# A change to a kernel

A Trainium2 kernel in raw Bass for eight cores. Each change is traced through the code before it is run; then its result is given, and at the end why.

## The inputs

From the reference program:

~~~python
kernel_name = 'mk_seq_preln_d2_jaxref_1024_8b3606'
~~~

The reference program's inputs, by name, type and shape, before any split over the cores:

~~~text
L0_attn_x: float32 [8, 2048, 1024]
L0_attn_Wq: float32 [1024, 1024]
L0_attn_bq: float32 [1024]
L0_attn_Wk: float32 [1024, 1024]
L0_attn_bk: float32 [1024]
L0_attn_Wv: float32 [1024, 1024]
L0_attn_bv: float32 [1024]
L0_attn_Wo: float32 [1024, 1024]
L0_attn_bo: float32 [1024]
L0_attn_decay_params: float32 [16, 2]
L0_attn_mix_weights: float32 [16, 2]
L0_ffn_weight: float32 [1024, 1024]
L0_ffn_bias: float32 [1024]
L1_attn_Wq: float32 [1024, 1024]
L1_attn_bq: float32 [1024]
L1_attn_Wk: float32 [1024, 1024]
L1_attn_bk: float32 [1024]
L1_attn_Wv: float32 [1024, 1024]
L1_attn_bv: float32 [1024]
L1_attn_Wo: float32 [1024, 1024]
L1_attn_bo: float32 [1024]
L1_attn_ln_gamma: float32 [1024]
L1_attn_ln_beta: float32 [1024]
L1_ffn_w_gate: float32 [2816, 1024]
L1_ffn_w_up: float32 [2816, 1024]
L1_ffn_w_down: float32 [1024, 2816]
~~~

## The kernel

This version passes the check below. Parts that the changes do not touch are left out, as marked.

~~~python
import numpy as np
import ml_dtypes
from contextlib import ExitStack
import concourse.bass as bass
import concourse.mybir as mybir
from concourse.bass_utils import run_bass_kernel_spmd
F32 = mybir.dt.float32
BF16 = mybir.dt.bfloat16
F16 = mybir.dt.float16
AF = mybir.ActivationFunctionType
ALU = mybir.AluOpType
AX = mybir.AxisListType
BFNP = ml_dtypes.bfloat16
T = 2048
D = 1024
NT = T // 128
NC = D // 128
NH = 16
NHP = 8
LNEPS = 1e-5
NI = 22
I_DIM = 2816
SB_LOW, SB_END = 16512, 229344
WD_AT = SB_END - (NI * D + 2 * NC * I_DIM) * 2
class Space:
    def __init__(self, nc, prefix, at):
        self.nc, self.prefix, self.at = nc, prefix, at
    def __call__(self, name, shape, dtype):
        size = int(np.prod(shape[1:])) * mybir.dt.size(dtype)
        t = self.nc.alloc_sbuf_tensor_at(self.prefix + name, shape, dtype, offset=self.at)
        self.at += (size + 31) // 32 * 32
        assert self.at <= SB_END, (self.prefix + name, self.at)
        return t
class Tally:
    def __init__(self, nc, name):
        self.sem = nc.alloc_semaphore(name)
        self.n = 0
    def up(self):
        self.n += 1
        return 1
class Common:
    def __init__(self, nc):
# ... lines 43 to 57 left out
        self.qk_in = [[nc.alloc_semaphore(f"qk_weights_in{n}{i}") for i in range(2)] for n in range(2)]
        self.wo_in = [nc.alloc_semaphore(f"wo_in{i}") for i in range(2)]
        self.w_loaded = nc.alloc_semaphore("ffn_weights_in")
def layer_norm_stats(v, x, lst, c, bn, nbn, mean_var):
    for i in range(2):
        v.bn_stats(lst[:, c + 6 * i:c + 6 * i + 6], x[:, i * 512:(i + 1) * 512]).then_inc(bn, 1)
    v.wait_ge(bn, nbn)
    v.bn_aggr(lst[:, c + 12:c + 14], lst[:, c:c + 12]).then_inc(mean_var, 1)
FP8 = mybir.dt.float8e4
U16 = mybir.dt.uint16
ROUND = float(2 ** 22)
def block_scales(v, dv, xg, bm, nblk, qmax, eps):
    v.wait_ge(dv.sem, dv.n)
    v.tensor_reduce(bm[:, 0:nblk].unsqueeze(2), xg, AX.X, ALU.max,
                    apply_absolute_value=True).then_inc(dv.sem, dv.up())
    yield
    v.wait_ge(dv.sem, dv.n)
    v.tensor_scalar(bm[:, nblk:2 * nblk], bm[:, 0:nblk], 1.0 / qmax, eps,
                    ALU.mult, ALU.max).then_inc(dv.sem, dv.up())
    yield
    v.wait_ge(dv.sem, dv.n)
    v.reciprocal(bm[:, 2 * nblk:3 * nblk], bm[:, nblk:2 * nblk]).then_inc(dv.sem, dv.up())
    yield
def quant_fp6(v, dv, x_ap, out_ap, scr, nblk, done, blk=32):
    W = nblk * blk
# ... lines 83 to 99 left out
class Prep:
    def __init__(self, nc, nm, at, jobs, slab, quant, blk):
        sb = Space(nc, nm, at)
        self.units = [(w, s, c, s0, ww) for w, s, nch, width, ww in jobs
                      for c in range(nch) for s0 in range(0, width, ww)]
        self.quant, self.blk, self.i = quant, blk, 0
        self.scr = {k: sb(k, [128, slab], dt)
                    for k, dt in (("q8", FP8),)}
        self.scr["bm"] = sb("bm", [128, 3 * slab // blk], F32)
        self.wch = [sb(f"wch{i}", [128, slab], F32) for i in range(2)]
        self.wqb = [sb(f"wqb{i}", [128, slab], BF16) for i in range(2)]
        self.loaded = [nc.alloc_semaphore(f"{nm}loaded{i}") for i in range(2)]
        self.quantised = nc.alloc_semaphore(nm + "quantised")
        self.stored = [nc.alloc_semaphore(f"{nm}stored{i}") for i in range(2)]
    def load(self, sp, i):
        w, s, c, s0, ww = self.units[i]
        if i >= 2:
            sp.wait_ge(self.quantised, i - 1)
        sp.dma_start(out=self.wch[i % 2][:, 0:ww],
                     in_=w.ap()[c * 128:(c + 1) * 128, s0:s0 + ww]).then_inc(self.loaded[i % 2], 16)
    def sync_units(self, sp, a, b):
        if a == 0:
            self.load(sp, 0)
        for i in range(a, min(b, len(self.units))):
            if i + 1 < len(self.units):
                self.load(sp, i + 1)
            w, s, c, s0, ww = self.units[i]
            sp.wait_ge(self.quantised, i + 1)
            sp.dma_start(out=s.ap()[c * 128:(c + 1) * 128, s0:s0 + ww],
                         in_=self.wqb[i % 2][:, 0:ww]).then_inc(self.stored[i % 2], 16)
    def vector_units(self, v, dv, a, b):
        for i in range(a, min(b, len(self.units))):
            ww = self.units[i][4]
            v.wait_ge(self.loaded[i % 2], 16 * (i // 2 + 1))
            if i >= 1:
                v.wait_ge(self.quantised, i)
            if i >= 2:
                v.wait_ge(self.stored[i % 2], 16 * (i // 2))
            yield from self.quant(v, dv, self.wch[i % 2][:, 0:ww], self.wqb[i % 2][:, 0:ww], self.scr,
                                  ww // self.blk, self.quantised)
    def sync_end(self, sp):
        n = len(self.units)
        sp.wait_ge(self.stored[0], 16 * ((n + 1) // 2))
        sp.wait_ge(self.stored[1], 16 * (n // 2))
class Prep4:
    def __init__(self, nc, nm, at, jobs):
        sb = Space(nc, nm, at)
        self.units = [(w, s, c, s0, ww) for w, s, nch, width, ww in jobs
                      for c in range(nch) for s0 in range(0, width, ww)]
        self.y = [sb(f"y{i}", [128, 1024], F32) for i in range(2)]
        self.q = [sb(f"q{i}", [128, 1024], BF16) for i in range(2)]
        self.mag = [sb(f"mag{i}", [128, 1024], BF16) for i in range(2)]
        self.bm = [sb(f"bm{i}", [128, 192], F32) for i in range(2)]
        self.wch = [sb(f"wch{i}", [128, 1024], F32) for i in range(4)]
        self.wqb = [sb(f"wqb{i}", [128, 1024], BF16) for i in range(4)]
        self.loaded = [nc.alloc_semaphore(f"{nm}loaded{i}") for i in range(4)]
        self.stored = [nc.alloc_semaphore(f"{nm}stored{i}") for i in range(4)]
        self.step = [nc.alloc_semaphore(f"{nm}lane_steps{i}") for i in range(2)]
        self.quantised = nc.alloc_semaphore(nm + "quantised")
    def load(self, sp, i):
        w, s, c, s0, ww = self.units[i]
        if i >= 4:
            sp.wait_ge(self.quantised, i - 3)
        sp.dma_start(out=self.wch[i % 4][:, 0:ww],
                     in_=w.ap()[c * 128:(c + 1) * 128, s0:s0 + ww]).then_inc(self.loaded[i % 4], 16)
    def sync_units(self, sp):
        n = len(self.units)
        for i in range(3):
            self.load(sp, i)
        for i in range(n):
            if i + 3 < n:
                self.load(sp, i + 3)
            w, s, c, s0, ww = self.units[i]
            sp.wait_ge(self.quantised, i + 1)
            sp.dma_start(out=s.ap()[c * 128:(c + 1) * 128, s0:s0 + ww],
                         in_=self.wqb[i % 4][:, 0:ww]).then_inc(self.stored[i % 4], 16)
    def sync_end(self, sp):
        for b in range(4):
            sp.wait_ge(self.stored[b], 16 * len(range(b, len(self.units), 4)))
    def lane(self, v, lane):
        for u in range(lane, len(self.units), 2):
            ww = self.units[u][4]
            nb, k, sem = ww // 16, 7 * (u // 2), self.step[lane]
            y, q, mag, bm, x = self.y[lane], self.q[lane], self.mag[lane], self.bm[lane], self.wch[u % 4]
            xg = x[:, 0:ww].rearrange("p (n i) -> p n i", i=16)
            yg = y[:, 0:ww].rearrange("p (n i) -> p n i", i=16)
            v.wait_ge(self.loaded[u % 4], 16 * (u // 4 + 1))
            if u >= 2:
                v.wait_ge(self.quantised, u - 1)
            v.tensor_reduce(bm[:, 0:nb].unsqueeze(2), xg, AX.X, ALU.max, apply_absolute_value=True).then_inc(sem, 1)
            yield
            v.wait_ge(sem, k + 1)
            v.tensor_scalar(bm[:, 64:64 + nb], bm[:, 0:nb], 1.0 / 6.0, 1e-12, ALU.mult, ALU.max).then_inc(sem, 1)
            yield
            v.wait_ge(sem, k + 2)
            v.reciprocal(bm[:, 128:128 + nb], bm[:, 64:64 + nb]).then_inc(sem, 1)
            yield
            v.wait_ge(sem, k + 3)
            v.tensor_tensor(yg, xg, bm[:, 128:128 + nb].unsqueeze(2).broadcast_to([128, nb, 16]), ALU.mult).then_inc(sem, 1)
            yield
            v.wait_ge(sem, k + 4)
            v.tensor_scalar(mag.bitcast(U16)[:, 0:ww], y.bitcast(U16)[:, 1:2 * ww:2], 0x7F80, 0x0B40,
                            ALU.bitwise_and, ALU.bitwise_or).then_inc(sem, 1)
            yield
            v.wait_ge(sem, k + 5)
            v.scalar_tensor_tensor(out=y[:, 0:ww], in0=mag[:, 0:ww], scalar=1.5 * ROUND, in1=y[:, 0:ww],
                                   op0=ALU.max, op1=ALU.add).then_inc(sem, 1)
            yield
            v.wait_ge(sem, k + 6)
            v.scalar_tensor_tensor(out=q[:, 0:ww], in0=mag[:, 0:ww], scalar=1.5 * ROUND, in1=y[:, 0:ww],
                                   op0=ALU.max, op1=ALU.subtract).then_inc(sem, 1)
            yield
            v.wait_ge(sem, k + 7)
            if u >= 4:
                v.wait_ge(self.stored[u % 4], 16 * (u // 4))
            v.tensor_tensor(self.wqb[u % 4][:, 0:ww].rearrange("p (n i) -> p n i", i=16),
                            q[:, 0:ww].rearrange("p (n i) -> p n i", i=16),
                            bm[:, 64:64 + nb].unsqueeze(2).broadcast_to([128, nb, 16]), ALU.mult).then_inc(self.quantised, 1)
            yield
    def vector_units(self, v):
        lanes = [self.lane(v, 0), self.lane(v, 1)]
        for _ in range(8 * len(self.units) // 2):
            for steps in lanes:
                next(steps, None)
                yield
def advance(steps, n):
    for _ in range(n):
        next(steps, None)
def build_fused():
    nc = bass.Bass("TRN2", target_bir_lowering=False)
    x0 = nc.dram_tensor("x", [T, D], F32, kind="ExternalInput")
    y = nc.dram_tensor("y", [T, D], F32, kind="ExternalOutput")
    x2 = nc.dram_tensor("xs2", [T, D], F32, kind="Internal")
    x3 = nc.dram_tensor("xs3", [T, D], F32, kind="Internal")
    def attn_dram(layer, pre):
        d = {}
        for nm, shape in (("wqT", [D, D]), ("wkT", [D, D]), ("wvT", [D, D]),
                          ("woT", [D, D]), ("bq_pc", [128, NC]), ("bk_pc", [128, NC]),
                          ("bv_row", [1, D]), ("bo_row", [1, D])):
            d[nm] = nc.dram_tensor(pre + nm, shape, F32, kind="ExternalInput")
        if layer == 0:
            d["dpmix"] = nc.dram_tensor(pre + "dpmix", [NH, 4], F32, kind="ExternalInput")
            d["gtab"] = nc.dram_tensor(pre + "gtab", [NH, NG], F16, kind="Internal")
        else:
            d["gb"] = nc.dram_tensor(pre + "gb", [1, 2 * D], F32, kind="ExternalInput")
        return d
    dv = Tally(nc, "vector_steps")
    dA = attn_dram(0, "a0_")
    f0_w = nc.dram_tensor("f0_w", [D, D], F32, kind="ExternalInput")
    f0_b = nc.dram_tensor("f0_b_row", [1, D], F32, kind="ExternalInput")
    f0_stg = nc.dram_tensor("f0_stg", [D, D], BF16, kind="Internal")
    dC = attn_dram(1, "a1_")
    f1_wg = nc.dram_tensor("f1_wg", [I_DIM, D], F32, kind="ExternalInput")
    f1_wu = nc.dram_tensor("f1_wu", [I_DIM, D], F32, kind="ExternalInput")
    f1_wd = nc.dram_tensor("f1_wd", [D, I_DIM], F32, kind="ExternalInput")
    stg_g = nc.dram_tensor("f1_stg_g", [I_DIM, D], BF16, kind="Internal")
    stg_u = nc.dram_tensor("f1_stg_u", [I_DIM, D], BF16, kind="Internal")
    stg_d = nc.dram_tensor("f1_stg_dn", [D, I_DIM], BF16, kind="Internal")
    cm = Common(nc)
    prep = Prep(nc, "p0_", cm.wo_at, [(f0_w, f0_stg, NC, D, D)], D, quant_fp6, 32)
    heads(nc, dv, "a0_", 0, cm, dA, x0, prep)
    rows0(nc, cm, dA, dC, x0, x2, f0_stg, f0_b)
    prep = Prep4(nc, "p1_", SB_END - 42 * 1024, [(f1_wg, stg_g, NI, D, D), (f1_wu, stg_u, NI, D, D),
                                                 (f1_wd, stg_d, NC, I_DIM, 704)])
    heads(nc, dv, "a1_", 1, cm, dC, x2, prep)
    weights = rows1(nc, cm, dC, x2, x3, (stg_g, stg_u, stg_d))
    ffn1(nc, cm, x3, y, stg_d, weights)
    return nc
NSTEP = NHP * 64
NG = 2 * T - 1
PROJECT_AT = [(), (), (0,), (1,), (2, 3), (4,), (5,), (6, 7)]
GROUPS = [(1, 0), (0, 0), (1, 1), (1, 2), (1, 3), (0, 1), (0, 2), (0, 3)]
def heads(nc, dv, pre, layer, cm, dram, x_d, prep):
    ctx = ExitStack()
    sb = Space(nc, pre, cm.rest)
    def ps(name, shape, dtype=F32):
        return ctx.enter_context(nc.psum_tensor(pre + name, shape, dtype))
    def sem(name):
        return nc.alloc_semaphore(pre + name)
    LAG = 3 if layer == 0 else 2
    NE, NM = LAG + 2, 3
    attn, u_fm, v_all, wqk, eye, ones, epsb = cm.attn, cm.u_fm, cm.v_all, cm.wqk, cm.eye, cm.ones, cm.epsb
    bq, bk = sb("bq", [128, NC], F32), sb("bk", [128, NC], F32)
    qkb = [[sb(f"{n}b{i}", [128, T], BF16) for i in range(2)] for n in "qk"]
    ebf = [sb(f"ebf{i}", [128, 1024], BF16) for i in range(NE)]
    lsum, rec = sb("lsum", [128, 512], F32), sb("rec", [128, 512], F32)
    if layer == 0:
        lst = sb("lst", [128, 2 * 16], F32)
        msk = [sb(f"msk{i}", [128, 1024], F32) for i in range(NM)]
        emask = [sb(f"emask{i}", [128, 2 * 4096], F16) for i in range(2)]
        dm = sb("dm", [16, 8], F32)
        dist, gtmp = emask[1].bitcast(F32)[0:16, 0:NG], [msk[n][0:16, :] for n in range(2)]
        gtab = emask[0][0:16, 0:NG]
        a32 = attn.bitcast(F32)
        xt = [a32[:, i * D:(i + 1) * D] for i in range(2)] + [qkb[j][1].bitcast(F32)[:, 0:D] for j in range(2)]
        bvb = a32[:, 2 * D:3 * D]
        ubf = [attn[:, 6 * D + i * D:7 * D + i * D] for i in range(2)]
        wv = attn[:, 8 * D:16 * D]
        assert sb.at <= cm.wo_at
    psS = [ps("psS0", [128, 1024]), ps("psS1", [128, 1024])]
    pA, pB, pj = [ps("pA0", [128, 512]), ps("pA1", [128, 512])], ps("pB", [128, 512]), ps("pj", [128, 512])
    ptr = [pA[0].bitcast(BF16), pB.bitcast(BF16)]
    def pqk(i):
        return pA[1] if i == 1 else pj
    def projecting(g):
        if g < 24:
            return 2 + g // 4, range(2 * (g % 4), 2 * (g % 4) + 2)
        if g < NSTEP - 40:
            return 8 + (g - 24) // 8, PROJECT_AT[g % 8]
        return None, ()
    c_in = sem("consts_in")
    w_in = cm.qk_in[layer]
    qk, qe = sem("qk_projected"), sem("qk_copied")
    sc, ex, pvd = sem("scores"), sem("exps"), sem("pv_done")
    lnd, rc, at = sem("sums_log"), sem("recip"), sem("attn_written")
    if layer == 0:
        bv_in, wv_in, c_one, eye_in = sem("bv_in"), sem("wv_in"), sem("ones_set"), sem("eye_in")
        x_in = [sem(f"x_in{i}") for i in range(4)]
        bn, mv_s, ln_s, rstd_s, u_s = sem("bn"), sem("mean_var"), sem("ln_var"), sem("rstd"), sem("u_written")
        tr, cp = sem("transposed"), sem("u_fm_copied")
        vp, ve = sem("v_projected"), sem("v_copied")
        mk = sem("masked")
        dm_in, dist_in = sem("decays_in"), sem("dist_in")
        mix_v, mix_a = sem("mix_vector"), sem("mix_scalar")
        g_a, g_v, tab_out = sem("decay_exp"), sem("decay_summed"), sem("decays_out")
        em_in = [sem(f"emask_in{i}") for i in range(2)]
    def gpsimd_heads(g):
        if layer == 0:
            g.dma_start(out=wv.rearrange("p (c f) -> p c f", c=NC),
                        in_=dram["wvT"].ap().rearrange("(c p) f -> p c f", p=128)).then_inc(wv_in, 16)
        for hp in range(NHP):
            if hp == 2 and layer == 0:
                prep.sync_units(g, 0, len(prep.units))
                prep.sync_end(g)
                g.dma_start(out=cm.wo[0][:].rearrange("p (c f) -> p c f", c=NC),
                            in_=dram["woT"].ap().rearrange("(c p) f -> p c f", p=128)).then_inc(cm.wo_in[0], 16)
            if hp < 2 and layer == 1:
                continue
            if hp >= 2:
                g.wait_ge(qk, 8 * (hp - 1))
            for j, src in enumerate((dram["wqT"], dram["wkT"])):
                g.dma_start(out=wqk[hp % 2][:, j * D:(j + 1) * D].rearrange("p (c f) -> p c f", c=NC),
                            in_=src.ap().rearrange("(c p) f -> p c f", p=128)
                            [:, :, hp * 128:(hp + 1) * 128]).then_inc(w_in[hp % 2], 16)
        if layer == 1:
            g.wait_ge(qk, 8 * NHP)
            g.dma_start(out=cm.wo[1].rearrange("p (c f) -> p c f", c=NC),
                        in_=dram["woT"].ap().rearrange("(c p) f -> p c f", p=128)).then_inc(cm.wo_in[1], 16)
    def load_emask(sp, hp):
        if hp >= 2:
            sp.wait_ge(mk, 64 * (hp - 1))
        for h2 in range(2):
            h = 2 * hp + h2
            sp.dma_start(out=emask[hp % 2][:, h2 * 4096:h2 * 4096 + 3968],
                         in_=bass.AP(dram["gtab"], h * NG, [[1, 128], [1, 3968]])).then_inc(em_in[hp % 2], 16)
    def sync_heads(sp):
        def load_x(t):
            if t >= 4:
                sp.wait_ge(u_s, t - 3)
            sp.dma_start(out=xt[t % 4], in_=x_d.ap()[t * 128:(t + 1) * 128, :]).then_inc(x_in[t % 4], 16)
        if layer == 0:
            load_x(0)
            sp.dma_start(out=eye[:], in_=cm.eye_d.ap()).then_inc(eye_in, 16)
            for t in range(1, 4):
                load_x(t)
            sp.dma_start(out=dm[:, 0:4], in_=dram["dpmix"].ap()).then_inc(dm_in, 16)
            sp.dma_start(out=bvb, in_=dram["bv_row"].ap().broadcast_to([128, D])).then_inc(bv_in, 16)
            sp.dma_start(out=dist, in_=cm.dist.ap().broadcast_to([16, NG])).then_inc(dist_in, 16)
        sp.dma_start(out=bq[:], in_=dram["bq_pc"].ap()).then_inc(c_in, 16)
        sp.dma_start(out=bk[:], in_=dram["bk_pc"].ap()).then_inc(c_in, 16)
        if layer == 0:
            for t in range(4, NT):
                load_x(t)
            sp.wait_ge(g_v, 4)
            sp.dma_start(out=dram["gtab"].ap(), in_=gtab).then_inc(tab_out, 16)
            sp.wait_ge(tab_out, 16)
            for hp in range(NHP):
                load_emask(sp, hp)
        else:
            prep.sync_units(sp)
            prep.sync_end(sp)
    def vector_heads(v):
        def decays():
            v.wait_ge(dm_in, 16)
            v.tensor_scalar(dm[:, 0:2], dm[:, 0:2], 0.01, 0.9999, ALU.max, ALU.min).then_inc(mix_v, 1)
            v.tensor_reduce(dm[:, 4:5], dm[:, 2:4], AX.X, ALU.max).then_inc(mix_v, 1)
            v.wait_ge(mix_v, 2)
            v.tensor_scalar(dm[:, 2:4], dm[:, 2:4], dm[:, 4:5], None, ALU.subtract).then_inc(mix_v, 1)
        def mix():
            v.wait_ge(mix_a, 2)
            v.tensor_reduce(dm[:, 5:6], dm[:, 2:4], AX.X, ALU.add).then_inc(mix_v, 1)
            v.wait_ge(mix_v, 4)
            v.reciprocal(dm[:, 6:7], dm[:, 5:6]).then_inc(mix_v, 1)
            v.wait_ge(mix_v, 5)
            v.tensor_scalar(dm[:, 2:4], dm[:, 2:4], dm[:, 6:7], 0.125, ALU.mult, ALU.mult).then_inc(mix_v, 1)
        def table(k):
            cw = min(1024, NG - 1024 * k)
            v.wait_ge(g_a, 2 * k + 2)
            v.tensor_tensor(gtab[:, 1024 * k:1024 * k + cw], gtmp[0][:, 0:cw], gtmp[1][:, 0:cw], ALU.add).then_inc(g_v, 1)
        def stats(t):
            v.wait_ge(x_in[t % 4], 16 * (t // 4 + 1))
            if t >= 2:
                v.wait_ge(u_s, t - 1)
            layer_norm_stats(v, xt[t % 4], lst, (t % 2) * 16, bn, 2 * t + 2, mv_s)
        def normalise(t):
            c0 = (t % 2) * 16
            v.wait_ge(rstd_s, t + 1)
            if t >= 2:
                v.wait_ge(tr, t - 1)
            v.tensor_scalar(ubf[t % 2], xt[t % 4], lst[:, c0 + 12:c0 + 13], lst[:, c0 + 14:c0 + 15],
                            ALU.subtract, ALU.mult).then_inc(u_s, 1)
        def v_copy(t):
            if t == 0:
                v.wait_ge(bv_in, 16)
            v.wait_ge(vp, t + 1)
            v.tensor_tensor(v_all[:, t * D:(t + 1) * D], psS[t % 2][:], bvb, ALU.add).then_inc(ve, 1)
        if layer == 0:
            v.memset(epsb[:], LNEPS).then_inc(c_one, 1)
            v.memset(ones[:], 1.0).then_inc(c_one, 1)
            units = prep.vector_units(v, dv, 0, len(prep.units))
            stats(0)
            for t in range(NT):
                if t + 1 < NT:
                    stats(t + 1)
                normalise(t)
                if t >= 2:
                    v_copy(t - 2)
                if t == 4:
                    decays()
                if t == 5:
                    mix()
                if 7 <= t < 11:
                    table(t - 7)
                if t >= 3:
                    advance(units, 6)
            v_copy(NT - 2)
            v_copy(NT - 1)
            for _ in units:
                pass
        def weigh(b):
            v.wait_ge(rc, b + 1)
            v.tensor_mul(attn[:, (b // 4) * T + (b % 4) * 512:(b // 4) * T + (b % 4 + 1) * 512],
                         pA[b % 2][:], rec[:]).then_inc(at, 1)
        def qk_copy(i):
            hp, (j, ts) = i // 8, GROUPS[i % 8]
            v.wait_ge(qk, i + 1)
            if hp >= 2:
                v.wait_ge(sc, 64 * (hp - 1))
            v.tensor_scalar(qkb[j][hp % 2][:, ts * 512:(ts + 1) * 512], pqk(i)[:],
                            (bq, bk)[j][:, hp:hp + 1], None, ALU.add).then_inc(qe, 1)
        if layer == 0:
            for g in range(NSTEP):
                hp, qb, kc = g // 64, g // 16 % 4, g % 16
                if g % 64 == 0:
                    v.wait_ge(em_in[hp % 2], 32 * (hp // 2 + 1))
                c0 = (T - 1) + qb * 512 - kc * 128
                m3 = msk[g % NM][:].rearrange("p (h w) -> p h w", h=2)
                p3 = psS[g % 2][:].rearrange("p (h w) -> p h w", h=2)
                em = emask[hp % 2][:]
                e3 = bass.AP(em.tensor, em.offset + 4094 - c0, [em.ap[0], [4096, 2], [-1, 512]])
                v.wait_ge(sc, g + 1)
                if g >= NM:
                    v.wait_ge(ex, g - NM + 1)
                v.tensor_tensor(m3, p3, e3, ALU.mult).then_inc(mk, 1)
                if kc == 2 and g >= 16:
                    weigh(g // 16 - 1)
        else:
            v.wait_ge(c_in, 32)
            qk_copy(0)
            qk_copy(1)
            units = prep.vector_units(v)
            for h in range(64):
                advance(units, 2)
                if h % 2 == 0 and h >= 2:
                    weigh(h // 2 - 1)
                if h < 3:
                    advance(units, 3)
                    qk_copy(2 + 2 * h)
                    advance(units, 5)
                    qk_copy(3 + 2 * h)
                else:
                    advance(units, 8)
                    if h < 59:
                        qk_copy(5 + h)
            for _ in units:
                pass
        weigh(31)
    def scalar_heads(s):
        def rstd(t):
            c0 = (t % 2) * 16
            s.wait_ge(mv_s, t + 1)
            s.activation(out=lst[:, c0 + 15:c0 + 16], in_=lst[:, c0 + 13:c0 + 14], func=AF.Ln, bias=epsb[:, 0:1]).then_inc(ln_s, 1)
            s.wait_ge(ln_s, t + 1)
            s.activation(out=lst[:, c0 + 14:c0 + 15], in_=lst[:, c0 + 15:c0 + 16], func=AF.Exp,
                         scale=np.float32(-0.5)).then_inc(rstd_s, 1)
        def u_copy(t):
            s.wait_ge(tr, t + 1)
            s.activation(out=u_fm[:].rearrange("p (c w) -> p c w", c=NC)[:, :, t * 128:(t + 1) * 128],
                         in_=ptr[t % 2][:].rearrange("p (c w) -> p c w", c=NC), func=AF.Identity,
                         bias=np.float32(0.0)).then_inc(cp, 1)
        def qk_copy(i):
            hp, (j, ts) = i // 8, GROUPS[i % 8]
            s.wait_ge(qk, i + 1)
            if hp >= 2:
                s.wait_ge(sc, 64 * (hp - 1))
            s.activation(out=qkb[j][hp % 2][:, ts * 512:(ts + 1) * 512], in_=pqk(i)[:], func=AF.Identity,
                         bias=(bq, bk)[j][:, hp:hp + 1]).then_inc(qe, 1)
        def table(k):
            cw = min(1024, NG - 1024 * k)
            if k == 0:
                s.wait_ge(dist_in, 16)
            else:
                s.wait_ge(g_v, k)
            for n in range(2):
                s.activation(out=gtmp[n][:, 0:cw], in_=dist[:, 1024 * k:1024 * k + cw], func=AF.Exp, scale=dm[:, n:n + 1],
                             bias=dm[:, 2 + n:3 + n]).then_inc(g_a, 1)
        if layer == 0:
            s.wait_ge(c_one, 1)
            rstd(0)
            for t in range(NT):
                if t + 1 < NT:
                    rstd(t + 1)
                u_copy(t)
                if t == 4:
                    s.wait_ge(mix_v, 3)
                    s.activation(out=dm[:, 0:2], in_=dm[:, 0:2], func=AF.Ln).then_inc(mix_a, 1)
                    s.activation(out=dm[:, 2:4], in_=dm[:, 2:4], func=AF.Exp).then_inc(mix_a, 1)
                if t == 6:
                    s.wait_ge(mix_v, 6)
                    s.activation(out=dm[:, 2:4], in_=dm[:, 2:4], func=AF.Ln).then_inc(mix_a, 1)
                    s.wait_ge(mix_a, 3)
                if 7 <= t < 11:
                    table(t - 7)
        s.wait_ge(c_in, 32)
        if layer == 0:
            for i in range(2):
                qk_copy(i)
        def recip(b):
            s.wait_ge(pvd, 16 * (b + 1))
            s.activation(out=lsum[:], in_=pB[:], func=AF.Ln).then_inc(lnd, 1)
            s.wait_ge(lnd, b + 1)
            if b:
                s.wait_ge(at, b)
            s.activation(out=rec[:], in_=lsum[:], func=AF.Exp, scale=np.float32(-1.0)).then_inc(rc, 1)
        for g in range(NSTEP):
            if g >= NE:
                s.wait_ge(pvd, g - NE + 1)
            if layer == 0:
                s.wait_ge(mk, g + 1)
                s.activation(out=ebf[g % NE][:], in_=msk[g % NM][:], func=AF.Exp).then_inc(ex, 1)
                i, cs = projecting(g)
                if NC - 1 in cs:
                    qk_copy(i)
            else:
                s.wait_ge(sc, g + 1)
                s.activation(out=ebf[g % NE][:], in_=psS[g % 2][:], func=AF.Exp,
                             scale=np.float32(0.125)).then_inc(ex, 1)
            if g % 16 == 0 and g >= 16:
                recip(g // 16 - 1)
        recip(31)
    def tensor_heads(pe):
        def transposes(t):
            if t == 0:
                pe.wait_ge(eye_in, 16)
            pe.wait_ge(u_s, t + 1)
            if t >= 2:
                pe.wait_ge(cp, t - 1)
            for c in range(NC):
                inst = pe.transpose(ptr[t % 2][:, c * 128:(c + 1) * 128], ubf[t % 2][:, c * 128:(c + 1) * 128], eye[:])
            inst.then_inc(tr, 1)
        def v_project(t):
            if t == 0:
                pe.wait_ge(wv_in, 16)
            pe.wait_ge(cp, t + 1)
            if t >= 2:
                pe.wait_ge(ve, t - 1)
            for half in range(2):
                for c in range(NC):
                    inst = pe.matmul(psS[t % 2][:, half * 512:(half + 1) * 512],
                                     u_fm[:, c * T + t * 128:c * T + (t + 1) * 128],
                                     wv[:, c * D + half * 512:c * D + half * 512 + 512], start=(c == 0), stop=(c == NC - 1))
            inst.then_inc(vp, 1)
        def qk_project(i, c):
            hp, (j, ts) = i // 8, GROUPS[i % 8]
            if c == 0:
                if i % 8 == 0:
                    pe.wait_ge(w_in[hp % 2], 32 * (hp // 2 + 1))
                if i >= 2:
                    pe.wait_ge(qe, i)
            w0, u = j * D + c * 128, u_fm[:, c * T + ts * 512:c * T + (ts + 1) * 512]
            pe.matmul(pqk(i)[0:64, :], wqk[hp % 2][:, w0:w0 + 64], u, start=(c == 0), stop=(c == NC - 1),
                      tile_position=(0, 0))
            inst = pe.matmul(pqk(i)[64:128, :], wqk[hp % 2][:, w0 + 64:w0 + 128], u, start=(c == 0), stop=(c == NC - 1),
                             tile_position=(0, 64))
            if c == NC - 1:
                inst.then_inc(qk, 1)
        if layer == 0:
            transposes(0)
            for t in range(NT):
                if t + 1 < NT:
                    transposes(t + 1)
                v_project(t)
            pe.wait_ge(ve, NT)
            pe.wait_ge(c_one, 2)
        for i in range(2):
            for c in range(NC):
                qk_project(i, c)
        scores_read = mk if layer == 0 else ex
        q_need = {0: 2, 4: 3, 8: 4, 12: 5, 16: 6, 32: 7, 48: 8}
        def scores(g):
            hp, qb, kc = g // 64, g // 16 % 4, g % 16
            qsl, ksl = slice(qb * 512, (qb + 1) * 512), slice(kc * 128, (kc + 1) * 128)
            q, k = qkb[0][hp % 2], qkb[1][hp % 2]
            if g % 64 in q_need:
                pe.wait_ge(qe, 8 * hp + q_need[g % 64])
            if g >= 2:
                pe.wait_ge(scores_read, g - 1)
            pe.matmul(psS[g % 2][:, 0:512], k[0:64, ksl], q[0:64, qsl], start=True, stop=True, tile_position=(0, 0))
            pe.matmul(psS[g % 2][:, 512:1024], k[64:128, ksl], q[64:128, qsl], start=True, stop=True,
                      tile_position=(64, 0)).then_inc(sc, 1)
        def weighted(g):
            hp, b, kc = g // 64, g // 16, g % 16
            vb = kc * D + hp * 128
            e, first, last = ebf[g % NE], kc == 0, kc == NT - 1
            pe.wait_ge(ex, g + 1)
            if first and b >= 2:
                pe.wait_ge(at, b - 1)
            pe.matmul(pA[b % 2][0:64, :], v_all[:, vb:vb + 64], e[:, 0:512], start=first, stop=last, tile_position=(0, 0))
            pe.matmul(pA[b % 2][64:128, :], v_all[:, vb + 64:vb + 128], e[:, 512:1024], start=first, stop=last,
                      tile_position=(0, 64))
            if first and b:
                pe.wait_ge(lnd, b)
            pe.matmul(pB[0:64, :], ones[:, 0:64], e[:, 0:512], start=first, stop=last, tile_position=(0, 0))
            pe.matmul(pB[64:128, :], ones[:, 0:64], e[:, 512:1024], start=first, stop=last,
                      tile_position=(0, 64)).then_inc(pvd, 1)
        for g in range(NSTEP + LAG):
            if g < NSTEP:
                scores(g)
                i, cs = projecting(g)
                for c in cs:
                    qk_project(i, c)
            if g >= LAG:
                weighted(g - LAG)
    with nc.Block() as block:
        block.sync(sync_heads)
        block.gpsimd(gpsimd_heads)
        block.vector(vector_heads)
        block.scalar(scalar_heads)
        block.tensor(tensor_heads)
    ctx.close()
def rows0(nc, cm, dA, dC, x_d, y_d, stg, fb_d):
    ctx = ExitStack()
    sb = Space(nc, "r0_", cm.rest)
    def ps(name, shape, dtype=F32):
        return ctx.enter_context(nc.psum_tensor("r0_" + name, shape, dtype))
    def sem(name):
        return nc.alloc_semaphore("r0_" + name)
    attn, u_fm, v_all, eye, ones, wo = cm.attn, cm.u_fm, cm.v_all, cm.eye, cm.ones, cm.wo[0]
    wf, wv = sb("wf", [128, NC * D], BF16), sb("wv", [128, NC * D], BF16)
    bvb = sb("bvb", [128, D], F32)
    fbr = sb("fbr", [1, D], BF16)
    lsta = sb("lsta", [128, 2 * 16], F32)
    lstb = cm.lst
    xt = [sb(f"xt{i}", [128, D], F32) for i in range(4)]
    u32 = sb("u32", [128, D], F32)
    q8, bm = sb("q8", [128, D], FP8), sb("bm", [128, 3 * 32], F32)
    xqb, xqT = [sb(f"xqb{i}", [128, D], BF16) for i in range(2)], [sb(f"xqT{i}", [128, D], BF16) for i in range(2)]
    ub = [sb(f"ub{i}", [128, D], BF16) for i in range(3)]
    assert sb.at <= cm.wo_at
    po, pf, pv = ps("po", [128, 1024]), ps("pf", [128, 1024]), ps("pv", [128, 1024])
    pxq, pu = ps("pxq", [128, 1024], BF16), ps("pu", [128, 1024], BF16)
    wf_in, wv_in, row_in, bv_in = sem("wf_in"), sem("wv_in"), sem("rows_in"), sem("bv_in")
    x_in, st = [sem(f"x_in{i}") for i in range(4)], [sem(f"stored{i}") for i in range(4)]
    om, oa, bna, mva, rsa, ua = sem("projected"), sem("added"), sem("bn"), sem("mean_var"), sem("rstd"), sem("u")
    q, tq, cq = Tally(nc, "r0_quant"), sem("xq_transposed"), sem("xq_copied")
    xq = sem("quantised")
    fm, fa, bnb, mvb, rsb, ubs = sem("ffn"), sem("ffn_added"), sem("bn1"), sem("mean_var1"), sem("rstd1"), sem("u1")
    tu, cu, vm, vc = sem("u1_transposed"), sem("u1_copied"), sem("v_projected"), sem("v_copied")
    small = Tally(nc, "r0_scalar_steps")
    def sync_r0(sp):
        def load(t):
            if t >= 4:
                sp.wait_ge(st[t % 4], 16 * (t // 4))
            sp.dma_start(out=xt[t % 4][:], in_=x_d.ap()[t * 128:(t + 1) * 128, :]).then_inc(x_in[t % 4], 16)
# ... lines 684 to 698 left out
    def gpsimd_r0(g):
        g.dma_start(out=cm.bo[0][:], in_=dA["bo_row"].ap()).then_inc(row_in, 16)
        g.dma_start(out=fbr[:], in_=fb_d.ap()).then_inc(row_in, 16)
        g.dma_start(out=cm.bo[1][:], in_=dC["bo_row"].ap()).then_inc(row_in, 16)
        g.dma_start(out=wv[:].rearrange("p (c f) -> p c f", c=NC),
                    in_=dC["wvT"].ap().rearrange("(c p) f -> p c f", p=128)).then_inc(wv_in, 16)
        for hp in range(2):
            for j, src in enumerate((dC["wqT"], dC["wkT"])):
                g.dma_start(out=cm.wqk[hp][:, j * D:(j + 1) * D].rearrange("p (c f) -> p c f", c=NC),
                            in_=src.ap().rearrange("(c p) f -> p c f", p=128)
                            [:, :, hp * 128:(hp + 1) * 128]).then_inc(cm.qk_in[1][hp], 16)
# ... lines 710 to 753 left out
        def rstd(lst, c, out):
            s.activation(out=lst[:, c:c + 1], in_=lst[:, c + 13:c + 14], func=AF.Ln, bias=cm.epsb[:, 0:1]).then_inc(small.sem, small.up())
            s.wait_ge(small.sem, small.n)
            s.activation(out=lst[:, c + 14:c + 15], in_=lst[:, c:c + 1], func=AF.Exp, scale=np.float32(-0.5)).then_inc(small.sem, small.up())
            s.activation(out=lst[:, c + 1:c + 2], in_=lst[:, c + 12:c + 13], func=AF.Copy, scale=np.float32(-1.0)).then_inc(small.sem, small.up())
            s.wait_ge(small.sem, small.n)
            s.activation(out=lst[:, c + 15:c + 16], in_=lst[:, c + 1:c + 2], func=AF.Copy, scale=lst[:, c + 14:c + 15]).then_inc(out, 1)
# ... lines 761 to 857 left out
def rows1(nc, cm, dram, x_d, y_d, stgs):
    ctx = ExitStack()
    sb = Space(nc, "r1_", SB_LOW + 8192 + NHP * T * 2 + NC * D * 2)
    def ps(name, shape, dtype=F32):
        return ctx.enter_context(nc.psum_tensor("r1_" + name, shape, dtype))
    def sem(name):
        return nc.alloc_semaphore("r1_" + name)
# ... lines 865 to 880 left out
        def load(t):
            if t >= 3:
                sp.wait_ge(st[t % 3], 16 * (t // 3))
            sp.dma_start(out=xt[t % 3][:], in_=x_d.ap()[t * 128:(t + 1) * 128, :]).then_inc(x_in[t % 3], 16)
        def weights(i):
            w, stg, c, n = chunks[i]
            sp.dma_start(out=w[:, c * n:(c + 1) * n], in_=stg.ap()[:, c * 128:(c + 1) * 128],
                         transpose=True).then_inc(cm.w_loaded, 16)
# ... lines 889 to 902 left out
    def gpsimd_r1(g):
        g.wait_ge(gb_in, 16)
        for t in range(NT):
            g.wait_ge(us, t + 1)
            g.tensor_tensor(xt[t % 3][:], xt[t % 3][:], gb[:, D:2 * D], ALU.add).then_inc(xb, 1)
    def vector_r1(v):
        def finish(t):
            c = (t % 2) * 16
            v.wait_ge(rs, t + 1)
            v.wait_ge(zs, t + 1)
            v.wait_ge(xb, t + 1)
            v.scalar_tensor_tensor(out=xt[t % 3][:], in0=yv[t % 2][:], scalar=lst2[:, c + 14:c + 15], in1=xt[t % 3][:],
                                   op0=ALU.mult, op1=ALU.add).then_inc(xo, 1)
# ... lines 916 to 932 left out
        def u(t):
            c = t * 16
            s.wait_ge(x_in[t % 3], 16 * (t // 3 + 1))
            if t >= 2:
                s.wait_ge(xo, t - 1)
            s.activation(out=yv[t % 2][:], in_=xt[t % 3][:], func=AF.Identity, scale=lst[:, c + 14:c + 15],
                         bias=lst[:, c + 15:c + 16]).then_inc(us, 1)
# ... lines 940 to 948 left out
    def tensor_r1(pe):
        pe.wait_ge(cm.wo_in[1], 16)
        for t in range(NT):
            if t >= 2:
                pe.wait_ge(ya, t - 1)
            for fs in range(2):
                fsl = slice(fs * 512, (fs + 1) * 512)
                for g in range(NHP):
                    pe.matmul(po[t % 2][:, fsl], attn[:, g * T + t * 128:g * T + (t + 1) * 128],
                              wo[:, g * D + fs * 512:g * D + (fs + 1) * 512], start=(g == 0), stop=False)
                inst = pe.matmul(po[t % 2][:, fsl], ones[0:1, :], cm.bo[1][0:1, fsl], start=False, stop=True)
            inst.then_inc(om, 1)
# ... lines 961 to 966 left out
    ctx.close()
    return wdT, wgT, wuT, first_down
ISL = [(k * 512, min((k + 1) * 512, I_DIM)) for k in range(6)]
NK = len(ISL)
LT = 4
def ffn1_order():
# ... lines 973 to 979 left out
    for m in range(NT * NK + LT):
# ... lines 981 to 983 left out
        if k in (4, 5) and t + 1 < NT:
            groups.append(("x", t + 1, k - 4))
    return pieces, {p: n for n, p in enumerate(pieces)}, {p: n for n, p in enumerate(groups)}
def ffn1(nc, cm, x_d, y_d, stg_d, weights):
    ctx = ExitStack()
    sb = Space(nc, "f1_", SB_LOW + 8192)
    def ps(name, shape, dtype=F32):
        return ctx.enter_context(nc.psum_tensor("f1_" + name, shape, dtype))
    def sem(name):
        return nc.alloc_semaphore("f1_" + name)
    NQ = 8
# ... lines 995 to 1020 left out
    def width(p):
        return 512 if p[0] == "x" else ISL[p[2]][1] - ISL[p[2]][0]
    def load(sp, t):
        if t >= 3:
            sp.wait_ge(st[t % 3], 16 * (t // 3))
        sp.dma_start(out=xt[t % 3][:], in_=x_d.ap()[t * 128:(t + 1) * 128, :]).then_inc(x_in[t % 3], 16)
# ... lines 1027 to 1040 left out
        def rstd_mean(t):
            c = (t % 2) * 16
            g.wait_ge(var, t + 1)
            g.tensor_tensor(lst[:, c + 15:c + 16], lst[:, c + 14:c + 15], mh[:], ALU.pow).then_inc(rstd, 1)
            g.wait_ge(rstd, t + 1)
            g.tensor_scalar(lst[:, c + 14:c + 15], lst[:, c + 12:c + 13], lst[:, c + 15:c + 16], -1.0,
                            ALU.mult, ALU.mult).then_inc(nmr, 1)
        def out(n):
            w = width(pieces[n])
            g.wait_ge(nq, n + 1)
            if n >= NQ:
                g.wait_ge(tr, group[pieces[n - NQ]] + 1)
            g.tensor_tensor(qb[n % NQ][:, 0:w].rearrange("p (b i) -> p b i", i=16),
                            qv[n % 2][:, 0:w].rearrange("p (b i) -> p b i", i=16),
                            bm[n % 4][:, 32:32 + w // 16].unsqueeze(2).broadcast_to([128, w // 16, 16]),
                            ALU.mult).then_inc(qs, 1)
# ... lines 1057 to 1068 left out
    def vector_f1(v):
        def stats(t):
            c = (t % 2) * 16
            v.wait_ge(x_in[t % 3], 16 * (t // 3 + 1))
            if t >= 2:
                v.wait_ge(xs, 2 * t - 2)
            for i in range(2):
                v.bn_stats(lst[:, c + 6 * i:c + 6 * i + 6], xt[t % 3][:, i * 512:(i + 1) * 512]).then_inc(bn, 1)
            v.wait_ge(bn, 2 * t + 2)
            v.bn_aggr(lst[:, c + 12:c + 14], lst[:, c:c + 12]).then_inc(mean_var, 1)
            v.wait_ge(mean_var, t + 1)
            v.tensor_scalar_add(lst[:, c + 14:c + 15], lst[:, c + 13:c + 14], LNEPS).then_inc(var, 1)
        def add(t):
            v.wait_ge(dn, NK * (t + 1))
            v.tensor_add(xt[t % 3][:], pd[:], xt[t % 3][:]).then_inc(ad, 1)
        def front_source(n):
            what, t, k = pieces[n]
            w = width(pieces[n])
            if what == "h":
                m = NK * t + k
                if n >= 2:
                    v.wait_ge(ys, n - 1)
                v.wait_ge(um, m + 1)
                v.wait_ge(sil, m + 1)
                v.tensor_tensor(src[n % 2][:, 0:w], pu[m % 2][:, 0:w], sg[m % 2][:, 0:w], ALU.mult).then_inc(sw, 1)
        def front_max(n):
            what, t, k = pieces[n]
            w = width(pieces[n])
            if what == "h":
                v.wait_ge(sw, NK * t + k + 1)
            else:
                v.wait_ge(xs, 2 * t + k + 1)
            if n >= 4:
                v.wait_ge(qs, n - 3)
            v.tensor_reduce(bm[n % 4][:, 0:w // 16].unsqueeze(2), src[n % 2][:, 0:w].rearrange("p (b i) -> p b i", i=16),
                            AX.X, ALU.max, apply_absolute_value=True).then_inc(rd, 1)
        def front_scale(n):
            nb = width(pieces[n]) // 16
            v.wait_ge(rd, n + 1)
            v.tensor_scalar(bm[n % 4][:, 32:32 + nb], bm[n % 4][:, 0:nb], 1.0 / 6.0, 1e-12,
                            ALU.mult, ALU.max).then_inc(scl, 1)
        def front_recip(n):
            nb = width(pieces[n]) // 16
            v.wait_ge(scl, n + 1)
            v.reciprocal(bm[n % 4][:, 64:64 + nb], bm[n % 4][:, 32:32 + nb]).then_inc(rcp, 1)
        def scaled(n):
            w = width(pieces[n])
            v.wait_ge(rcp, n + 1)
            if n >= 2:
                v.wait_ge(ts, n - 1)
            v.tensor_tensor(yv[n % 2][:, 0:w].rearrange("p (b i) -> p b i", i=16),
                            src[n % 2][:, 0:w].rearrange("p (b i) -> p b i", i=16),
                            bm[n % 4][:, 64:64 + w // 16].unsqueeze(2).broadcast_to([128, w // 16, 16]),
                            ALU.mult).then_inc(ys, 1)
        def back_sum(n):
            w = width(pieces[n])
            v.wait_ge(ab, n + 1)
            if n >= 1:
                v.wait_ge(nq, n)
            v.scalar_tensor_tensor(out=tv[:, 0:w], in0=av[n % 2][:, 0:w], scalar=1.5 * ROUND, in1=yv[n % 2][:, 0:w],
                                   op0=ALU.max, op1=ALU.add).then_inc(ts, 1)
        def back_round(n):
            w = width(pieces[n])
            v.wait_ge(ts, n + 1)
            if n >= 2:
                v.wait_ge(qs, n - 1)
            v.scalar_tensor_tensor(out=qv[n % 2][:, 0:w], in0=av[n % 2][:, 0:w], scalar=1.5 * ROUND, in1=tv[:, 0:w],
                                   op0=ALU.max, op1=ALU.subtract).then_inc(nq, 1)
        N = len(pieces)
# ... lines 1138 to 1174 left out
        def magnitude(n):
            w = width(pieces[n])
            s.wait_ge(ys, n + 1)
            if n >= 2:
                s.wait_ge(nq, n - 1)
            s.activation(out=av[n % 2][:, 0:w], in_=yv[n % 2][:, 0:w], func=AF.Abs, scale=np.float32(ROUND)).then_inc(ab, 1)
        def silu(m):
            t, k = m // NK, m % NK
            w = ISL[k][1] - ISL[k][0]
            s.wait_ge(gm, m + 1)
            if m >= 2:
                s.wait_ge(sw, m - 1)
            s.activation(out=sg[m % 2][:, 0:w], in_=pg[m % 2][:, 0:w], func=AF.Silu).then_inc(sil, 1)
        def x_source(n):
            what, t, k = pieces[n]
            c = (t % 2) * 16
            if n >= 2:
                s.wait_ge(ys, n - 1)
            s.wait_ge(nmr, t + 1)
            s.activation(out=src[n % 2][:], in_=xt[t % 3][:, k * 512:(k + 1) * 512], func=AF.Identity,
                         scale=lst[:, c + 15:c + 16], bias=lst[:, c + 14:c + 15]).then_inc(xs, 1)
        def copy_x(t, half):
            e = group[("x", t, half)]
            s.wait_ge(tr, e + 1)
            if t >= 2:
                s.wait_ge(um, NK * (t - 1))
            s.activation(out=xqT[t % 2][:, half * 512:(half + 1) * 512], in_=ptr[e % 2][:, 0:512], func=AF.Identity,
                         bias=np.float32(0.0)).then_inc(ev, 1)
        def copy_h(m):
            p = ("h", m // NK, m % NK)
            e, w = group[p], width(p)
            s.wait_ge(tr, e + 1)
            if m >= 3:
                s.wait_ge(dn, m - 2)
            s.activation(out=hqT[m % 3][:, 0:w], in_=ptr[e % 2][:, 0:w], func=AF.Identity,
                         bias=np.float32(0.0)).then_inc(ev, 1)
# ... lines 1211 to 1234 left out
        def transposes(p):
            e, n = group[p], at[p]
            pe.wait_ge(qs, n + 1)
            if e >= 2:
                pe.wait_ge(ev, e - 1)
            for c in range(width(p) // 128):
                inst = pe.transpose(ptr[e % 2][:, c * 128:(c + 1) * 128], qb[n % NQ][:, c * 128:(c + 1) * 128], eye[:])
            inst.then_inc(tr, 1)
# ... lines 1243 to 1293 left out
def _attn_host_inputs(Wq, bq, Wk, bk, Wv, bv, Wo, bo):
    d = {}
    d["wqT"] = np.ascontiguousarray(Wq.T)
    d["wkT"] = np.ascontiguousarray(Wk.T)
    d["wvT"] = np.ascontiguousarray(Wv.T)
    d["woT"] = np.ascontiguousarray(Wo.T)
    d["bq_pc"] = np.ascontiguousarray(bq.reshape(NC, 128).T)
    d["bk_pc"] = np.ascontiguousarray(bk.reshape(NC, 128).T)
    d["bv_row"] = np.ascontiguousarray(bv.reshape(1, D))
    d["bo_row"] = np.ascontiguousarray(bo.reshape(1, D))
    return d
_progs = {}
def _get_prog(name, builder):
    if name not in _progs:
        _progs[name] = builder()
    return _progs[name]
def kernel(L0_attn_x, L0_attn_Wq, L0_attn_bq, L0_attn_Wk, L0_attn_bk,
           L0_attn_Wv, L0_attn_bv, L0_attn_Wo, L0_attn_bo,
# ... lines 1312 to 1339 left out
    res = run_bass_kernel_spmd(
        ncF, [dict(ins, x=np.ascontiguousarray(x[b])) for b in cores],
        core_ids=cores)
    return np.stack([np.asarray(res.results[b]["y"]) for b in cores],
                    axis=0).astype(np.float32)
~~~

## The check

Each version is built for the chip and then run in the instruction-level simulator with its race detector on. The run must end, and the outputs must be finite and agree with the reference within bounds. A version can fail by a data race, a semaphore race, a deadlock, NaN or inf, wrong values, a read of memory that it has not written, or a refusal by the build. The simulator fills memory that was never written with NaN and refuses most reads of bytes that still belong to an earlier tile.

## Change 1, to the kernel above

~~~diff
--- before.py
+++ after.py
@@ -302,9 +302,14 @@
     def pqk(i):
         return pA[1] if i == 1 else pj
     def projecting(g):
-        if g < 24:
-            return 2 + g // 4, range(2 * (g % 4), 2 * (g % 4) + 2)
-        if g < NSTEP - 40:
+        if g < 2:
+            return 2, range(4 * g, 4 * g + 4)
+        if g < 18:
+            c = 2 * ((g - 2) % 4)
+            return 3 + (g - 2) // 4, range(c, c + 2)
+        if 20 <= g < 24:
+            return 7, range(2 * g - 40, 2 * g - 38)
+        if 24 <= g < NSTEP - 40:
             return 8 + (g - 24) // 8, PROJECT_AT[g % 8]
         return None, ()
     c_in = sem("consts_in")
@@ -470,13 +475,14 @@
             units = prep.vector_units(v)
             for h in range(64):
                 advance(units, 2)
+                if h < 3:
+                    qk_copy(2 + 2 * h)
                 if h % 2 == 0 and h >= 2:
                     weigh(h // 2 - 1)
                 if h < 3:
-                    advance(units, 3)
-                    qk_copy(2 + 2 * h)
                     advance(units, 5)
                     qk_copy(3 + 2 * h)
+                    advance(units, 3)
                 else:
                     advance(units, 8)
                     if h < 59:
~~~

### Trace

1. Hunks in order.
 - `projecting(g)`: step-to-chunk map for groups 2 to 7 in both layers. It touches PSUM bank `pj`, semaphores `qk` and `qe`, buffers `qkb[..][0]`, and the layer 0 Scalar test `NC - 1 in cs`.
 - Vector loop, layer 1: for h<3 `qk_copy(2 + 2 * h)` moves ahead of `weigh`, and the advances become 2, 5, 3 around the copies. It touches `qkb`, `pj`, `pA`, `rec`, `at`, `qe` and the prep lanes.

2. The map by hand.
 - i=2: g=0 chunks 0..3, g=1 chunks 4..7.
 - i=3: g=2..5 with c=0,2,4,6. i=4: g=6..9. i=5: g=10..13. i=6: g=14..17; at g=17, (17-2)//4=3 and c=6, so chunks 6,7.
 - g=18 and 19 reach `return None, ()`.
 - i=7: g=20 chunks 0,1, through g=23 chunks 6,7.
 - g=24 gives i=8 with `PROJECT_AT[0]`, as before; the upper bound 472 still returns None.
 
 Each group gets chunks 0..7 once in order, so `start=(c == 0)` and `stop` bracket one accumulation. At g=18, `for c in cs` is empty and `7 in ()` is false, so None is never divided.

3. Are q/k columns written before scores read them? New last steps for i=2..7 are 1,5,9,13,17,23. `q_need` asks qe 3 at g=4 (i=2), 4 at g=8 (i=3), 5 at g=12 (i=4), 6 at g=16 (i=5), 7 at g=32, 8 at g=48. Each producer is issued earlier, and `pe.wait_ge(qe, ...)` enforces completion. Conversely, an early copy of i=2 writes k columns 512..1023 while scores 0..3 read 0..511: disjoint.

4. Is `pj` overwritten before its copy? Group i=3 at g=2 begins with `pe.wait_ge(qe, i)`, hence qe 3, met only after copy 2 completes. For i=2, qe 2 covers copies 0 and 1. The same line covers i=7 at g=20 (qe 7). `pA[1]` serves only i=1, and its first weighted write is block 1, after qe 2. PSUM banks stay separated.

5. Layer 0 cycles (LAG 3, NE 5, copies on Scalar).
 - g=1: Scalar does exp(1), then copy 2 waiting qk 3. Tensor issues chunk 7 of i=2 after scores(1), with no score-read wait. Tensor at g=2 waits qe 3; exp(1) needs mk 2, and mk 2 needs sc 2: already issued.
 - g=5: exp(5) needs mk 6 and pvd 1; weighted(0) was issued at loop 3. Copy 3 needs qk 4 from loop 5, whose scores(5) needs mk 4. Tensor at 6 needs qe 4. No cycle.
 - Around 16: Scalar recip(0) needs pvd 16, from weighted(15) at loop 18. Does Tensor meet a qe wait first that Scalar can satisfy only later? i=6 starts at 14 with qe 6, supplied by Scalar step 13. Loops 15..18 have no project wait beyond that, and g=16 needs qe 6, met. scores(18) needs mk 17, with Vector at 16 needing ex 14. So recip(0) runs, then exp(17), copy 6, then Tensor i=7 at 20 sees qe 7.
 - g=23: exp(23) needs pvd 19, from weighted(18) at loop 21; copy 7 needs qk 8 at loop 23. i=8 starts at 26.

6. Layer 1 (LAG 2, NE 4, copies on Vector). Vector order is now copies 0,1,2,3,4,5,6, weigh(0), copy 7, then copy 8 at h=3. Increasing order keeps qe counts meaningful.
 Can copy 6 before weigh(0) block? It waits qk 7, at loop 17. scores(17) needs ex 16; exp(15) needs pvd 12, from weighted(11) at loop 13. Weighted blocks 0 and 1 do not wait on `at` (`b >= 2`). So copy 6 finishes without weigh(0). Weigh(0) then waits rc 1: recip(0) needs pvd 16, weighted(15) at loop 17. Copy 7 waits qk 8 at loop 23, needing exp(21) finished; exp(22) and exp(21) need no `at`. recip(1), the first to need `at` 1, is at Scalar step 32. weighted(32) at loop 34 waits at 1, already given.

7. Prep lanes. Advances per h stay 2+5+3=10, matching 2+3+5. Are lane slots disturbed by the moved copies? `lane` waits on its own `step`, `loaded`, `stored` and `quantised`; the lane sequence itself is unchanged. Sync waits only on `quantised` and DMA completions, so a Vector stall on `qk` cannot hold back what Vector awaits.

8. Weights: could `wqk[0]` be reloaded early? GpSimd's `g.wait_ge(qk, 8 * (hp - 1))` waits 8 for hp=2, and the eighth qk increment still ends i=7. Single incrementing engines for `qk` and `qe` per layer leave no ambiguous wait.

9. Forecast: no fault was found. The riskiest access is i=3 into `pj` at g=2, one step after i=2 ends; `pe.wait_ge(qe, i)` closes it. The riskiest order, copy 6 ahead of weigh(0), closes by `if first and b >= 2`. The version should pass.

Verdict before the run: it passes the check (chance of passing: 95 in 100).

### Result

The version passed the check.

## Why change 1 passed

A near version deadlocked:

~~~text
DeadlockException: Deadlock detected!
simulate(): machine quiescent with 5 timeline(s) still parked — deadlock:
  Core 0: ACT waits for PE, PE waits for ACT.
  Core 0: ACT is stuck at I-2303 (EventSemaphore, just before kernel.py:543): a0_pv_done (Sem118) is 15 and must be >= 16. PE I-4823 (Matmult, kernel.py:637) would add 1, but comes 9 instructions after I-4814, where PE is stuck; 496 more instructions would add to it.
  Core 0: PE is stuck at I-4814 (EventSemaphore, just before kernel.py:594): a0_qk_copied (Sem115) is 6 and must be >= 7. ACT I-2311 (Activation, kernel.py:509) would add 1, but comes 8 instructions after I-2303, where ACT is stuck; 57 more instructions would add to it.
[cut]
~~~

From that version to this one:

~~~diff
--- before.py
+++ after.py
@@ -305,7 +305,9 @@
         if g < 2:
             return 2, range(4 * g, 4 * g + 4)
-        if g < 22:
+        if g < 18:
             c = 2 * ((g - 2) % 4)
             return 3 + (g - 2) // 4, range(c, c + 2)
+        if 20 <= g < 24:
+            return 7, range(2 * g - 40, 2 * g - 38)
         if 24 <= g < NSTEP - 40:
             return 8 + (g - 24) // 8, PROJECT_AT[g % 8]
~~~

The tightest place is layer 0 around step 18. Scalar runs exp(16), then `recip(0)`, which holds at `s.wait_ge(pvd, 16 * (b + 1))`, that is 16. Only at Scalar step 17, after that, does copy 6 raise `qe` to 7. The sixteenth `pvd` comes from weighted(15), and with LAG 3 Tensor issues it at loop 18, after that loop's projections.

In the near version `if g < 22:` puts group 7 at g=18..21. At g=18 `pe.wait_ge(qe, i)` asks for 7 before weighted(15). The message gives exactly this cycle: `a0_pv_done` is 15 and must be >= 16, `a0_qk_copied` is 6 and must be >= 7. Tensor stands at I-4814, nine instructions ahead of the matmul I-4823 that Scalar awaits, and Scalar at I-2303, eight ahead of copy 6 at I-2311.

With `if g < 18:` and `if 20 <= g < 24:`, g=18 and g=19 project nothing. Weighted(15) issues, `recip(0)` runs, copy 6 follows, and the wait for 7 at g=20 is met. The message shows the rule: each missing increment comes after the instruction where its engine is stuck, and an increment cannot come from behind a blocked wait. Layer 1, where Vector makes the copies and LAG is 2, already has weighted(15) at loop 17.

On a chip. No chip run of this version is shown, and a pass in the simulator leaves that open.

The trace in hindsight. The forecast was right. Step 5 decided it: it asked whether Tensor meets a `qe` wait before Scalar can satisfy it, and placed weighted(15) at loop 18, `recip(0)` before copy 6, and group 7 at 20. The near version's message confirms that order. Recounted: groups 2 to 7 end at steps 1, 5, 9, 13, 17 and 23; exp(23) needs `pvd` 19 from weighted(18) at loop 21; layer 1's copy 6 needs `qk` 7 at loop 17, independent of weigh(0). Step 9 named group 3 at g=2 as the riskiest access; the near version's failure was at group 7, which step 5 had closed. The pass settles the ordering doubts of steps 5 and 6 for the simulator. No step rested on left-out lines.

To carry over. When projection work moves to other loop steps, check each wait it carries against the work issued later in the same loop body: the engine that must satisfy the wait may first be waiting for that later work, as Scalar's `recip` was here.
